# Transformer layer: normalised causal attention followed by a block-quantised gated feed-forward

A Trainium2 kernel in raw Bass, and a series of changes to it. Each change is traced through the code, then its result is given.

The kernel programs five engines by hand and orders them with counting semaphores; most targets carry an offset `ONE`, a batch index and a running count. For each batch, Vector and Pool normalise x tiles, PE transposes them into PSUM, and Scalar and Vector split each transposed tile into a high and a low float32r part. PE then projects queries, keys and values and walks eight head pairs, with Scalar taking exponentials, Pool adding them up and SP moving rows through DRAM scratch. Feed-forward weights are quantised in units beside the attention batches and stored to `wq`. The feed-forward then runs as a pipeline over row tiles: quantise x, gate and up matmuls, SiLU, quantise h, down matmul and residual add.

## The inputs

The reference program's inputs, by name, type and shape:

~~~text
L0_attn_x: float32 [8, 1024, 512]
L0_attn_W_attn: float32 [512, 1536]
L0_attn_b_attn: float32 [1536]
L0_attn_W_proj: float32 [512, 512]
L0_attn_b_proj: float32 [512]
L0_ffn_w_gate: float32 [1408, 512]
L0_ffn_w_up: float32 [1408, 512]
L0_ffn_w_down: float32 [512, 1408]
~~~

## The kernel

This version passes the check below. Parts that the changes do not touch are left out, as marked.

~~~python
from contextlib import ExitStack
import concourse.bass as bass
from concourse import mybir
P = 128
ALU = mybir.AluOpType
ACT = mybir.ActivationFunctionType
AX = mybir.AxisListType
F32 = mybir.dt.float32
F32R = mybir.dt.float32r
BF16 = mybir.dt.bfloat16
HEADS = 16
EPS = 1e-5
MASKED = -1e30
BLK = 16
ROUND = float(2 ** 22)
TIE = 1.0 - 2.0 ** -24
MIN_SCALE = 1e-12
class Memory:
    def __init__(self, nc):
        self.nc, self.top, self.start = nc, -(-nc.sbuf_base // 32) * 32, {}
    def after(self, name, shape, dt=F32):
        self.start[name] = self.top
# ... lines 23 to 27 left out
    def over(self, name, shape, dt, below, skip=0):
        return self.nc.alloc_sbuf_tensor_at(name, shape, dt, offset=self.start[below] + skip)
class Shared:
    pass
def attention(nc, ctx, banks, memory, shared, x, w_attn, b_attn, w_proj, b_proj, w_gate, w_up, w_down, qk_scratch, ones_scratch,
              inv_scratch, acc, wq):
    B, S, D = x.shape
    HD = D // HEADS
    KC = D // P
    ST = S // P
    HG = P // HD
    G = HEADS // HG
    PAIRS = HEADS // 2
    HP = 2 * HD
    QC = 512
    NQ = S // QC
    PER = QC // P
    NQK = 2 * G * NQ
    SCALE = float(HD) ** -0.5
    KS = 3 * HD
    KM = KS + 2
    PAIRED = 6
    PARTS = [[(range(h, h + 1), max(c * QC, kt * P), (c + 1) * QC - max(c * QC, kt * P))
              for c in reversed(range(NQ)) if (c + 1) * QC > kt * P for h in range(2)] for kt in range(PAIRED)]
    PARTS += [[(range(2), kt * P, (ST - kt) * P)] for kt in range(PAIRED, ST)]
    NPARTS = sum(len(parts) for parts in PARTS)
    PART0 = [sum(len(parts) for parts in PARTS[:kt]) for kt in range(ST + 1)]
    ST_RING, SLOTS, XR = 3, 4, 4
    RINGED = 5
# ... lines 57 to 60 left out
    PT_COLS = 2 * P * sum(ST - k for k in range(RINGED - 1))
    TAIL0 = {kt: 2 * P * sum(ST - k for k in range(RINGED, kt)) for kt in range(RINGED, ST)}
    TAIL = 2 * P * sum(ST - k for k in range(RINGED, ST))
    def summed(p):
        return ST if p < PAIRS - 2 else RINGED if p < PAIRS - 1 else 3
    SUM_ORDER = [*range(1, ST)]
    FREED = {0: 1, 1: 1, 2: 2, 3: 3, 4: 4}
    SUMS0 = [sum(summed(k) - 1 for k in range(p)) for p in range(PAIRS)]
    SUMS = SUMS0[-1] + summed(PAIRS - 1) - 1
    TILES = 2 * ST
    TILE = [(h, q) for h in range(2) for t in range(ST // 2) for q in (ST // 2 + t, ST // 2 - 1 - t)]
    STEPS = ["T MT T MT S0 S1 T P3 MT T MT S2 S3 T MT M2 M3",
# ... lines 73 to 79 left out
    VECTOR_STEPS = "R R R R R R R Y0 Y1 DEN R R R R R R INV MAX R R R"
    FLAT = " ".join(STEPS).split()
    EARLY = TILES - FLAT[:FLAT.index("MAX")].count("T")
    AHEAD_OF_ALL = 6
    AFTER_DEN = EARLY + FLAT[:FLAT.index("DEN")].count("T")
    PV_HERE = [int(step[1:]) for u in range(ST) for step in STEPS[u].split() if step[0] == "P" and int(step[1:]) < u]
    PV_LATER = [int(step[1:]) for u in range(ST) for step in STEPS[u].split() if step[0] == "P" and int(step[1:]) >= u]
    PV_AT = {kt: i for i, kt in enumerate(PV_HERE + PV_LATER)}
    def tile_of(n):
        return divmod(TILES + EARLY + n, TILES)
    assert FLAT.count("T") == TILES and sorted(PV_AT) == list(range(ST))
    assert PV_HERE[0] == 0 and (PV_HERE + PV_LATER)[-2:] == [ST - 2, ST - 1]
    AHEAD = 2 * NQ
    QK = [(g, r, c) for c in range(NQ) for g in range(AHEAD // 2) for r in range(2)]
    QK += [(g, r, c) for g in range(AHEAD // 2, G) for r in range(2) for c in range(NQ)]
    GROUP0 = max(i for i, (g, _, _) in enumerate(QK) if g == 0) + 1
    OUT = [*range(ST // 2, ST), *range(ST // 2)]
    PROJ = """QK0 QK1 QK2 T4 QK3 T5 V0 T6 V1 T7 V2 QK4 QK5 V3 V4 V5 QK6 QK7
              QK8 QK9 QK10 QK11 QK12 QK13 QK14 QK15 V6 V7""".split()
    PROJ = [(use.rstrip("0123456789"), int(use.lstrip("TQKV"))) for use in PROJ]
    DENSE = [use for use in PROJ if use[0] != "T"] + [("P", k) for k in range(ST)]
    DN = {use: i for i, use in enumerate(DENSE)}
    ND = len(DENSE)
    assert NQ == 2 and XR == PER and AHEAD == ST - XR and len(QK) == NQK and len(PROJ) == NQK + ST + ST - XR
    assert ND % 2 == 0
    F = w_gate.shape[0]
    FC = F // P
    UNITS = 3 * FC
    PER_BATCH = 4
    GATE, UP, DOWN = range(3)
    LEFT = [(UP, FC - 1), *((DOWN, u) for u in range(B - 1, FC))]
    REST = [(0, FC - B + 1, GATE, B - 1), (FC - B + 1, B - 1, UP, B - 1)]
    assert UNITS == B * PER_BATCH + 1 and D == KC * P and PER_BATCH == 4 and len(LEFT) == PER_BATCH + 1
    NB = D // BLK
    sb = memory.after
    def sem(name):
        return ctx.enter_context(nc.semaphore(name))
# ... lines 117 to 143 left out
    ps_s = banks.enter_context(nc.psum_tensor("ps_s", [P, S], F32))
    ps_st = banks.enter_context(nc.psum_tensor("ps_st", [P, ST_RING, 512], F32))
    ps_y = banks.enter_context(nc.psum_tensor("ps_y", [P, QC], F32))
    ps_dense = banks.enter_context(nc.psum_tensor("ps_dense", [P, 2, 512], F32))
# ... lines 148 to 197 left out
    ONE = 1
    LOOPED = [*x_in, bn_part, bn_tile, var_eps, rstd, normed, kept, d_full, t_full, t_hi, t_lo, qk_hi, qk_lo, *qk_out,
# ... lines 200 to 202 left out
    DMA = 16
    LOADS = 7
    LOADS_AFTER = {GROUP0 - 1: LOADS, 6: 1, 7: 1, 8: 1, 9: 1, 10: 2, 11: 1}
    POOL_W = 2
    def w_stage(k):
        return pt[:, k * 3 * D:(k + 1) * 3 * D]
# ... lines 209 to 211 left out
    def bank(kind, i):
        return ps_dense[:, DN[kind, i] % 2]
# ... lines 214 to 219 left out
    X_SUMS = (1, 3)
    SUMMED_IN = {p: max((k for k in range(p) if (k in X_SUMS) == (p in X_SUMS)), default=None) for p in range(PAIRS)}
    def sums(p, h):
        return both_sums(p)[:, h]
# ... lines 224 to 227 left out
    def by_tile(a):
        return a.rearrange("p (t n) -> p t n", n=P)
# ... lines 230 to 233 left out
    def parity_tiles(kt, s):
        return kt + (s - kt) % 2
    def exps_of_parity(kt, h, s):
        return by_tile(exps(kt)[:, h])[:, parity_tiles(kt, s) - kt::2]
# ... lines 238 to 240 left out
    def y_cols(kt, s):
        return slice(parity_tiles(kt, s) // 2 * P, QC)
# ... lines 243 to 246 left out
    def maxima_bank(p):
        return ps_s[:, 0:P] if p == 0 else ps_dense[:, 0, 0:P]
    def y_bank(p):
        return ps_dense[:, 1] if p % 2 == 0 else ps_y[:, :]
    def den_bank(p):
        return ps_dense[:, 0] if p < PAIRS - 1 else ps_s[:, 0:QC]
    NDEN = PAIRS - 1
    unit_space = [pt[:, i * 5 * D:(i + 1) * 5 * D].rearrange("p (a n) -> p a n", a=5) for i in range(2)]
    unit_scales = [pt[:, 10 * D + i * 3 * NB:10 * D + (i + 1) * 3 * NB].rearrange("p (a n) -> p a n", a=3) for i in range(2)]
    LINKS = 5
    def turn(b, i):
        return b * PER_BATCH + i
    def unit_of(b, rest, i):
# ... lines 260 to 267 left out
    def slot_turns(b, i):
        return b * (PER_BATCH // 2) + i // 2
    DOWN_READY = FC - 2
    PIECES_AT = [(), (), (0,), (1,), (2,), (3, 4), (5,), (6, 7)]
    def beside_projection(final):
        return (3, 4) if final else (2, 3)
    def filled(eng, b, kind, i):
        eng.wait_ge(d_full, ONE + b * ND + DN[kind, i] + 1)
    def x_bank(t, first=False):
        return ps_s[:, 0:D] if first and t == XR - 1 else ps_st[:, t % ST_RING]
    TWOS = [("QK", 8, 0), ("QK", 8, 2), ("QK", 9, 1), ("QK", 10, 0), ("QK", 10, 2), ("QK", 11, 1), ("QK", 12, 0), ("QK", 12, 2)]
    BESIDE = {at: [(0, 2 * i), (0, 2 * i + 1)] for i, at in enumerate(TWOS)}
    BESIDE["QK", 13, 1] = "MAX"
    for i, at in enumerate([("QK", 14, 1), ("QK", 15, 1), ("V", 6, 1)]):
        BESIDE[at] = [(1, 2 * i), (1, 2 * i + 1)]
    assert len(TWOS) * 2 == TILES and AHEAD_OF_ALL >= EARLY + FLAT[:FLAT.index("S0")].count("T")
    NEEDS = {("QK", i): (c + 1) * PER for i, (_, _, c) in enumerate(QK)}
    NEEDS.update({("V", t): t + 1 for t in range(ST)})
    def batches(eng, body):
        with eng.Fori(0, B - 1) as b:
            body(b, False)
        body(B - 1, True)
    def batches_in_line(body):
        for b in range(B):
            body(b, b == B - 1)
    def batches_and_rest_in_line(body):
        for first, end, matrix, unit in REST:
            for b in range(first, end):
                body(b, False, (matrix, unit - first))
        body(B - 1, True, None)
    def batches_and_rest(eng, body):
        for first, end, matrix, unit in REST:
            with eng.Fori(first, end) as b:
                body(b, False, (matrix, unit - first))
        body(B - 1, True, None)
    def sync(sp):
        for t in range(XR):
            sp.dma_start(xs[:, t], x[0, t * P:(t + 1) * P, :]).then_inc(x_in[t], DMA)
        for k in range(KC):
            sp.dma_start(w_stage(k), w_attn[k * P:(k + 1) * P, :]).then_inc(w_load[k], DMA)
# ... lines 308 to 322 left out
        def body(b, final, rest):
            for t in range(XR, ST):
                load_x(b, t)
            def load_unit(i):
                matrix, u = unit_of(b, rest, i)
                space = unit_space[i % 2][:, 0]
                if matrix == DOWN:
                    space = space.rearrange("p (r n) -> p r n", n=P)
                sp.dma_start(space, weights(matrix, u)).then_inc(q_in[i % 2], DMA)
            def store_unit(i):
                matrix, u = unit_of(b, rest, i)
                sp.wait_ge(q_lo, ONE + turn(b, i) + 1)
                for half in range(2):
                    sp.dma_start(wq[half, :, matrix * FC + u], unit_space[i % 2][:, 3 + half]).then_inc(q_out[i % 2], DMA)
# ... lines 337 to 339 left out
            def stack_loads(p):
# ... lines 341 to 345 left out
                return [(p, *load) for load in loads]
            def load(p, dst, src):
                sp.dma_start(dst.bitcast(F32), src).then_inc(stack_in[p % SLOTS], DMA)
            def maxima(p):
                sp.wait_ge(m_lo, ONE + b * PAIRS + p + 1)
                for j in range(2):
                    sp.dma_start(stack(p)[KS + j:KS + j + 1, 0:2].rearrange("o h (t n) -> o h t n", t=ST).bitcast(F32),
                                 mr[:, j].bitcast(F32)).then_inc(m_in, DMA)
# ... lines 354 to 357 left out
            for i, (g, r, c) in enumerate(QK):
                sp.wait_ge(qk_lo, ONE + b * NQK + i + 1)
                sp.dma_start(qk_scratch[r, :, g, :, c * QC:(c + 1) * QC].rearrange("l p n -> p l n"),
                             stage[:, i % 2].bitcast(F32)).then_inc(qk_out[i % 2], DMA)
                if i == GROUP0 - 1:
                    sent = sp.snap(ONE + b * (NQK // 2) * DMA + GROUP0 // 2 * DMA)
                    for h in range(2):
                        sp.wait_ge(qk_out[h], sent)
                if i == GROUP0 - 1 and final:
                    sp.wait_ge(q_q, ONE + turn(b, 0) + 1)
                    load_unit(2)
                for _ in range(LOADS_AFTER.get(i, 0)):
                    load(*waiting.pop(0))
                if i == 6:
                    store_unit(0)
                if i == 7:
                    store_unit(1)
                if i == 11 and final:
                    store_unit(2)
                if i == NQK - 2:
                    maxima(0)
            assert not waiting
            later = stack_loads(2) + stack_loads(3)
            sp.wait_ge(v_done, ONE + b * ST + ST)
            load(*later.pop(LOADS - 1))
            sent = sp.snap(ONE + b * (NQK // 2) * DMA + (NQK // 2) * DMA)
            for h in range(2):
                sp.wait_ge(qk_out[h], sent)
            late = later[-4:]
            for args in later[:-4]:
                load(*args)
            def den_rows(p):
                sp.wait_ge(den_copy, ONE + b * NDEN + p + 1)
                for r in range(2 * 2):
                    rows = QC // den.shape[1]
                    sp.dma_start(den[r * rows:(r + 1) * rows, :],
                                 dn[r * HD:r * HD + 1].rearrange("o (a k) -> o a k", k=den.shape[1])).then_inc(den_in, DMA)
            def inverses(p):
                sp.wait_ge(inverted, ONE + b * NDEN + p + 1)
                sp.dma_start(inv_scratch.rearrange("h (a k) -> (h a) k", k=den.shape[1]), inv[:, :]).then_inc(inv_out, DMA)
            def spread(p):
                sp.wait_ge(inv_out, ONE + b * NDEN * DMA + (p + 1) * DMA)
                for r in range(2 * 2):
                    sp.dma_start(ob[r * HD:(r + 1) * HD, 0],
                                 inv_scratch[r // 2, r % 2 * QC:(r % 2 + 1) * QC].unsqueeze(0).to_broadcast([HD, QC]))\
                      .then_inc(inv_in, DMA)
            for p in range(PAIRS):
                if p:
                    den_rows(p - 1)
                    inverses(p - 1)
                if p + 1 < PAIRS:
                    maxima(p + 1)
                if p == 0:
                    for args in late:
                        load(*args)
                else:
                    spread(p - 1)
                if p == PAIRS - 3:
                    sp.wait_ge(den_full, ONE + b * PAIRS + X_SUMS[-1] + 1)
                    if final:
                        shared.load_first(sp)
                    else:
                        for t in range(XR):
                            load_x(b + 1, t)
                if p + SLOTS < PAIRS:
                    sp.wait_ge(st_exp, ONE + b * PAIRS * NPARTS + (p + 1) * NPARTS)
                    for args in stack_loads(p + SLOTS):
                        load(*args)
            sp.wait_ge(den_full, ONE + b * PAIRS + PAIRS)
            for i in beside_projection(final):
                load_unit(i)
            if final:
                shared.load_second(sp)
                sp.wait_ge(o_sum, ONE + b * ST + ST - 1)
                for half in range(2):
                    for u in range(DOWN_READY):
                        sp.dma_start(shared.wd[:, half, u].bitcast(F32), wq[half, :, 2 * FC + u]).then_inc(wd_in, DMA)
        batches_and_rest(sp, body)
    def gpsimd(pool):
        pool.memset(ident[:, :], 0.0)
# ... lines 438 to 450 left out
        def inv_std(b, t, n=1):
            pool.wait_ge(bn_tile, ONE + b * ST + t + n)
            var = mv[:, t:t + n, 1]
            nc.gpsimd.tensor_tensor(var, var, eps[:, :].to_broadcast([P, n]), ALU.add).then_inc(var_eps, n)
            pool.wait_ge(var_eps, ONE + b * ST + t + n)
            nc.gpsimd.tensor_tensor(var, var, mhalf[:, :].to_broadcast([P, n]), ALU.pow).then_inc(rstd, n)
        inv_std(0, 0, XR)
        pool.wait_ge(w_hi, POOL_W + 1)
        nc.gpsimd.tensor_tensor(wa[:, 1, POOL_W], w_stage(POOL_W), wa[:, 0, POOL_W].bitcast(F32),
                                ALU.subtract).then_inc(w_lo_pool, 1)
        def body(b, final):
            for t in range(XR, ST):
                inv_std(b, t)
            def x_and_bias(t):
                pool.wait_ge(res_in[t % 2], ONE + b * (ST // 2) * DMA + (t // 2 + 1) * DMA)
                nc.gpsimd.tensor_tensor(res[:, t % 2], res[:, t % 2], bp[:, :], ALU.add).then_inc(o_res, 1)
            def sum_up(p, kt):
                pool.wait_ge(st_exp, ONE + b * PAIRS * NPARTS + p * NPARTS + PART0[kt + 1])
                if kt > 1:
                    pool.wait_ge(summed_up, ONE + b * SUMS + SUMS0[p] + kt - 1)
                both = both_sums(p)
                cols = slice(kt * P, S)
                if kt == 1:
                    nc.gpsimd.tensor_tensor(both[:, :, cols], exps(0)[:, :, cols], exps(1), ALU.add).then_inc(summed_up, 1)
                else:
                    nc.gpsimd.tensor_tensor(both[:, :, cols], both[:, :, cols], exps(kt), ALU.add).then_inc(summed_up, 1)
            for i in range(2):
                pool.wait_ge(qk_out[i], ONE + b * (NQK // 2) * DMA + (NQK // 2) * DMA)
            for p in range(PAIRS):
                if p == PAIRS - 1 and not final:
                    inv_std(b + 1, 0, XR)
                if SUMMED_IN[p] is not None:
                    pool.wait_ge(den_full, ONE + b * PAIRS + SUMMED_IN[p] + 1)
                for kt in SUM_ORDER[:summed(p) - 1]:
                    sum_up(p, kt)
            pool.wait_ge(bias_sum, 1)
            for t in range(ST):
                x_and_bias(t)
        batches(pool, body)
    def vector(dve):
        def stats(b, t):
            dve.wait_ge(x_in[t % XR], ONE + b * (ST // XR) * DMA + (t // XR + 1) * DMA)
            nc.vector.bn_stats(st6[:, t % 2], xs[:, t % XR]).then_inc(bn_part, 1)
            if t == 0:
                dve.wait_ge(kept, ONE + b)
            dve.wait_ge(bn_part, ONE + b * ST + t + 1)
            nc.vector.memset(carrier[:, :], 0.0)
            nc.vector.bn_aggr(mv[:, t], st6[:, t % 2]).then_inc(bn_tile, 1)
        def norm(b, t):
            dve.wait_ge(rstd, ONE + b * ST + t + 1)
            nc.vector.tensor_scalar(xs[:, t % XR], xs[:, t % XR], mv[:, t, 0:1], mv[:, t, 1:2],
                                    ALU.subtract, ALU.mult).then_inc(normed, 1)
        def low_of_x(b, t, first=False):
            dve.wait_ge(t_hi, ONE + b * ST + t + 1)
            cols = slice(t * P, (t + 1) * P)
            nc.vector.tensor_tensor(arena[:, 1, :, cols], x_bank(t, first).rearrange("p (k n) -> p k n", k=KC),
                                    arena[:, 0, :, cols].bitcast(F32), ALU.subtract).then_inc(t_lo, 1)
        def low_of_w(k):
            dve.wait_ge(w_hi, k + 1)
            nc.vector.tensor_tensor(wa[:, 1, k], w_stage(k), wa[:, 0, k].bitcast(F32), ALU.subtract).then_inc(w_lo, 1)
        for t in range(XR):
            stats(0, t)
        for t in range(XR):
            norm(0, t)
        for k in range(POOL_W):
            low_of_w(k)
        dve.wait_ge(bv_load, DMA)
        dve.wait_ge(consts, 2)
        for k in range(KC):
            nc.vector.tensor_scalar(yt[:, k, 0:P], ident[:, :], 0.0, bvc[:, k:k + 1], ALU.mult, ALU.add).then_inc(bias_cols, 1)
        for k in range(POOL_W + 1, KC):
            low_of_w(k)
        for t in range(XR):
            low_of_x(0, t, first=True)
        dve.wait_ge(b_load, 2 * DMA)
        dve.wait_ge(bias_full, 1)
        nc.vector.tensor_tensor(bp[:, :], ps_y[:, :], bp[:, :], ALU.add).then_inc(bias_sum, 1)
        def body(b, final):
            def row_max(p, n):
                h, q = TILE[n]
                dve.wait_ge(s_full, ONE + b * PAIRS * TILES + p * TILES + n + 1)
                nc.vector.tensor_reduce(mx[:, h * ST + q:h * ST + q + 1], scores_bank(p, n)[:, 0:(q + 1) * P], axis=AX.X,
                                        op=ALU.max, negate=True).then_inc(s_max, 1)
            def split_max(p):
                dve.wait_ge(m_full, ONE + b * PAIRS + p + 1)
# ... lines 536 to 540 left out
            def copy_den(p):
                if p == 0:
                    dve.wait_ge(o_out[0], ONE + b * (ST // 2) * DMA)
                else:
                    dve.wait_ge(y_div, ONE + b * PAIRS * 2 + p * 2)
                dve.wait_ge(den_full, ONE + b * PAIRS + p + 1)
                nc.vector.tensor_copy(dn, den_bank(p)).then_inc(den_copy, 1)
            def invert(p):
                dve.wait_ge(den_in, ONE + b * NDEN * 4 * DMA + (p + 1) * 4 * DMA)
                nc.vector.reciprocal(inv[:, :], den[:, :]).then_inc(inverted, 1)
            def invert_last():
                dve.wait_ge(y_div, ONE + b * PAIRS * 2 + (PAIRS - 1) * 2)
                dve.wait_ge(den_full, ONE + b * PAIRS + PAIRS)
                nc.vector.reciprocal(dn, den_bank(PAIRS - 1)).then_inc(last_inverted, 1)
            def divide(p, halves=(0, 1)):
# ... lines 556 to 565 left out
            def add(k):
                if k >= 2:
                    dve.wait_ge(o_out[k % 2], ONE + b * (ST // 2) * DMA + (k // 2) * DMA)
                elif k == 0:
                    dve.wait_ge(y_div, ONE + b * PAIRS * 2 + PAIRS * 2)
                dve.wait_ge(o_res, ONE + b * ST + k + 1)
                filled(dve, b, "P", k)
                nc.vector.tensor_tensor(ob[:, k % 2], bank("P", k), res[:, k % 2], ALU.add).then_inc(o_sum, 1)
# ... lines 574 to 608 left out
            def low_of_unit(i):
                n = turn(b, i)
                dve.wait_ge(q_out[i % 2], ONE + slot_turns(b, i) * 2 * DMA)
                dve.wait_ge(q_hi, ONE + n + 1)
                nc.vector.tensor_tensor(unit_space[i % 2][:, 4].bitcast(F32R), ps_y[:, :], unit_space[i % 2][:, 3],
                                        ALU.subtract).then_inc(q_lo, 1)
# ... lines 615 to 698 left out
                if k == 3:
                    round_unit(two)
                if k == 4:
                    low_of_unit(one)
                if k == 6:
                    low_of_unit(two)
        batches_in_line(body)
    def scalar(act):
        act.dma_start(bvc[:, :], b_attn[2 * D:3 * D].rearrange("(g p) -> p g", p=P),
                      allow_slow_non_contiguous=True).then_inc(bv_load, DMA)
        for k in range(KC):
            act.wait_ge(w_load[k], DMA)
            nc.scalar.activation(wa[:, 0, k], w_stage(k), ACT.Copy).then_inc(w_hi, 1)
        def high_of_x(b, t, first=False):
            act.wait_ge(t_full, ONE + b * ST + t + 1)
            nc.scalar.activation(arena[:, 0, :, t * P:(t + 1) * P],
                                 x_bank(t, first).rearrange("p (k n) -> p k n", k=KC), ACT.Copy).then_inc(t_hi, 1)
        for t in range(XR):
            high_of_x(0, t, first=True)
        act.wait_ge(b_load, 2 * DMA)
        def body(b, final, rest):
            def magnitudes(i):
                n = turn(b, i)
                act.wait_ge(q_t, ONE + n + 1)
                nc.scalar.activation(unit_space[i % 2][:, 2], unit_space[i % 2][:, 1], ACT.Abs, scale=ROUND).then_inc(q_abs, 1)
            def high_of_unit(i):
                n = turn(b, i)
                act.wait_ge(q_out[i % 2], ONE + slot_turns(b, i) * 2 * DMA)
                act.wait_ge(q_full, ONE + n + 1)
                nc.scalar.activation(unit_space[i % 2][:, 3].bitcast(F32R), ps_y[:, :], ACT.Copy).then_inc(q_hi, 1)
            def store_unit(i):
                matrix, u = unit_of(b, rest, i)
                act.wait_ge(q_lo, ONE + turn(b, i) + 1)
                for half in range(2):
                    act.dma_start(wq[half, :, matrix * FC + u], unit_space[i % 2][:, 3 + half]).then_inc(q_out[i % 2], DMA)
            for kind, i in PROJ:
# ... lines 735 to 751 left out
                nc.scalar.activation(stage[:, i % 2, 0].bitcast(F32R), bank("QK", i), ACT.Identity,
                                     bias=bqk[:, r * G + g:r * G + g + 1]).then_inc(qk_hi, 1)
            def load(k):
                t = OUT[k]
                act.wait_ge(o_sum, ONE + b * ST + max(k - 1, 0))
                act.dma_start(res[:, k % 2], x[b, t * P:(t + 1) * P, :]).then_inc(res_in[k % 2], DMA)
            for i in range(2):
                act.wait_ge(q_out[i], ONE + (slot_turns(b, 2 + i) + (i == 0 and final)) * 2 * DMA)
            if final:
                act.wait_ge(v_done, ONE + b * ST + ST)
                act.wait_ge(qk_lo, ONE + b * NQK + NQK)
            for p in range(PAIRS):
                for kt in range(ST):
                    if kt == RINGED - 1:
                        act.wait_ge(pv_done, ONE + b * PAIRS * ST + p * ST + PV_AT[1] + 1)
                        act.wait_ge(summed_up, ONE + b * SUMS + SUMS0[p] + FREED[1])
                    elif kt < RINGED and p:
                        last = RINGED - 1 if kt == 1 else kt
                        act.wait_ge(pv_done, ONE + b * PAIRS * ST + (p - 1) * ST + PV_AT[last] + 1)
                        act.wait_ge(summed_up, ONE + b * SUMS + SUMS0[p - 1] + FREED[last])
                    if kt == RINGED:
                        if p:
                            act.wait_ge(den_full, ONE + b * PAIRS + p)
                            act.wait_ge(pv_done, ONE + b * PAIRS * ST + p * ST)
                        else:
                            act.wait_ge(o_sum, ONE + b * ST)
                            act.wait_ge(o_out[1], ONE + b * (ST // 2) * DMA)
                            for i in range(2):
                                act.wait_ge(qk_out[i], ONE + b * (NQK // 2) * DMA + (NQK // 2) * DMA)
                        nc.scalar.activation(both_sums(p)[:, :, 0:P], exps(0)[:, :, 0:P], ACT.Copy).then_inc(first_sums, 1)
                    for i, (heads, q, n) in enumerate(PARTS[kt]):
                        w = p * NPARTS + PART0[kt] + i
# ... lines 784 to 793 left out
            if final:
                shared.abs_first(act)
            act.wait_ge(den_full, ONE + b * PAIRS + PAIRS)
            for k in range(2):
                load(k)
# ... lines 799 to 804 left out
            for k, t in enumerate(OUT):
                act.wait_ge(o_sum, ONE + b * ST + k + 1)
                act.dma_start(acc[b, t * P:(t + 1) * P, :], ob[:, k % 2]).then_inc(o_out[k % 2], DMA)
                if k + 2 < ST:
# ... lines 809 to 814 left out
                    high_of_unit(one)
                if k == 5:
                    high_of_unit(two)
                if k == 6:
                    store_unit(one)
            store_unit(two)
        batches_and_rest_in_line(body)
    def tensor(pe):
        pe.wait_ge(consts, 2)
        def transpose_x(b, t, first=False):
            pe.wait_ge(t_lo, ONE + b * ST + (0 if first else max(t - ST_RING + 1, 0)))
            pe.wait_ge(normed, ONE + b * ST + t + 1)
            for k in range(KC):
                last = nc.tensor.transpose(x_bank(t, first)[:, k * P:(k + 1) * P], xs[:, t % XR, k * P:(k + 1) * P],
                                           ident[:, :])
            last.then_inc(t_full, 1)
        for t in range(XR):
            transpose_x(0, t, first=True)
        pe.wait_ge(p_load, DMA)
        for k in range(KC):
            pe.wait_ge(bias_cols, k + 1)
            last = nc.tensor.matmul(ps_y[:, :], yt[:, k, 0:P], wp[:, k, :], start=k == 0, stop=k == KC - 1)
        last.then_inc(bias_full, 1)
        pe.wait_ge(w_lo, KC - 1)
        pe.wait_ge(w_lo_pool, 1)
        def body(b, final):
            def emptied(kind, i):
                n = DN[kind, i] - 2
                if n < 0:
                    if b:
                        pe.wait_ge(o_sum, ONE + (b - 1) * ST + ST + n + 1)
                    return
                k, j = DENSE[n]
                s, per = {"QK": (qk_lo, NQK), "V": (v_done, ST), "P": (o_sum, ST)}[k]
                pe.wait_ge(s, ONE + b * per + j + 1)
            def beside(use, third):
                tiles = BESIDE.get((*use, third), ())
# ... lines 852 to 889 left out
            def maxima(p):
                pe.wait_ge(s_max, ONE + b * PAIRS * TILES + (p + 1) * TILES)
                nc.tensor.transpose(maxima_bank(p), mx[:, :], ident[:, :]).then_inc(m_full, 1)
# ... lines 893 to 900 left out
            def transposed_scores(p, kt, i):
# ... lines 902 to 905 left out
                if w == ST_RING - 1:
                    pe.wait_ge(s_max, ONE + b * PAIRS * TILES + TILES + AHEAD_OF_ALL)
                pe.wait_ge(st_exp, ONE + b * PAIRS * NPARTS + max(w - ST_RING + 1, 0))
                diagonal = q == kt * P
                for j, h in enumerate(heads):
# ... lines 911 to 914 left out
            def mask_transposed(p, kt, i):
                heads, _, n = PARTS[kt][i]
                w = p * NPARTS + PART0[kt] + i
                if len(heads) == 1:
                    nc.tensor.matmul(ps_st[:, w % ST_RING, 0:P], causal[:, :], identb[:, :], start=False,
                                     stop=True).then_inc(st_full, 1)
                else:
                    nc.tensor.matmul(ps_st[:, w % ST_RING, 0:2 * n].rearrange("p (h n) -> p h n", h=2)[:, :, 0:P], causal[:, :],
                                     identb[:, :].unsqueeze(1).to_broadcast([P, 2, P]), start=False, stop=True).then_inc(st_full, 1)
            def times_v(p, kt):
                if kt == 0 and p == 0:
# ... lines 926 to 931 left out
                        continue
                    for h in range(2):
                        last = nc.tensor.matmul(by_tile(y_bank(p)[y_rows(h, s), y_cols(kt, s)]), v_head(kt, p, h),
                                                exps_of_parity(kt, h, s), start=kt == 0, stop=kt == ST - 2 + s)
                last.then_inc(pv_done, 1)
            def denominators(p):
                pe.wait_ge(summed_up, ONE + b * SUMS + SUMS0[p] + summed(p) - 1)
                pe.wait_ge(first_sums, ONE + b * PAIRS + p + 1)
                if p + 2 < PAIRS:
                    pe.wait_ge(s_max, ONE + b * PAIRS * TILES + (p + 2) * TILES + AFTER_DEN // 2 * 2)
                for s in range(2):
                    for h in range(2):
                        last = nc.tensor.matmul(by_tile(den_bank(p)[y_rows(h, s)]), ones[:, :], by_tile(sums(p, h))[:, s::2],
                                                start=True, stop=summed(p) == ST)
                for kt in range(summed(p), ST):
                    for s in range(2):
                        if parity_tiles(kt, s) >= ST:
                            continue
                        for h in range(2):
                            last = nc.tensor.matmul(by_tile(den_bank(p)[y_rows(h, s), y_cols(kt, s)]), ones[:, :],
                                                    exps_of_parity(kt, h, s), start=False, stop=kt == ST - 2 + s)
                last.then_inc(den_full, 1)
            split = 0
            for use in PROJ:
# ... lines 956 to 960 left out
                if NEEDS[use] > split:
                    split = NEEDS[use]
                    pe.wait_ge(t_lo, ONE + b * ST + split)
                if kind == "QK":
                    g, r, c = QK[i]
# ... lines 966 to 1046 left out
    def projected(eng):
        eng.wait_ge(o_sum, ONE + B * ST)
# ... lines 1049 to 1054 left out
def feed_forward(nc, ctx, memory, shared, x, F, acc, wq, out):
    N, D = x.shape
    KC, FC = D // P, F // P
    NT = N // P
    CH = [(f, min(512, F - f)) for f in range(0, F, 512)]
    TR = [(f, min(8, FC - f)) for f in range(0, FC, 8)]
    assert len(CH) == 3 and len(TR) == 2
    X_AT = FC * 3 * 2 // 3
    DMA = 16
    def sem(name):
        return ctx.enter_context(nc.semaphore(name))
# ... lines 1066 to 1084 left out
    ps = ctx.enter_context(nc.psum_tensor("f_ps", [P, 3, 2, 512], F32))
    ps_o = ctx.enter_context(nc.psum_tensor("f_ps_o", [P, D], F32))
    ps_h = ctx.enter_context(nc.psum_tensor("f_ps_h", [P, 512], F32))
    SLOT = [0, 1, 0]
# ... lines 1089 to 1104 left out
    LINKS = 5
# ... lines 1106 to 1128 left out
    PIECES = [(0, 0, 5), (0, 5, 5), (0, 10, 5), (0, 15, 7), (1, 0, 2), (1, 2, 8), (1, 10, 8), (1, 18, 4)]
    DOWN_LOADS = 2 * (FC - 2) + 2
# ... lines 1131 to 1162 left out
    def load_first(sp):
        shared.x_read(sp)
        sp.dma_start(xt[:, :], x[0:P, :]).then_inc(x_in, DMA)
    def load_second(sp):
        sp.wait_ge(x_t, 1)
        sp.dma_start(xt[:, :], x[P:2 * P, :]).then_inc(x_in, DMA)
    shared.load_first, shared.load_second = load_first, load_second
    def quantise_x(dve, t):
        dve.wait_ge(x_in, t * DMA + DMA)
        if not isinstance(t, int) or t:
            dve.wait_ge(xt_lo, t)
        nc.vector.tensor_scalar(xd[:, :], xt[:, :], norm_stats[:, bass.ds(t, 1), 0], norm_stats[:, bass.ds(t, 1), 1],
                                ALU.subtract, ALU.mult).then_inc(x_n, 1)
        dve.wait_ge(x_n, t + 1)
        quantise(x_chain, t * LINKS, xd[:, :], xq[:, :], xd[:, :], xa[:, :], xsc, x_t, x_abs, t + 1,
                 (x_d, t + 1, x_q))
    def low_of_x(dve, t):
        dve.wait_ge(xt_hi, t + 1)
        nc.vector.tensor_tensor(xqt[:, 1], ps[:, 2, 0].rearrange("p (k n) -> p k n", k=KC),
                                xqt[:, 0].bitcast(F32), ALU.subtract).then_inc(xt_lo, 1)
    def vector(dve):
# ... lines 1184 to 1187 left out
        def quantise_last_h(n, aside):
            f, k = TR[n]
            cols, of_scales = slice(f * P, (f + k) * P), slice(f * P // BLK, (f + k) * P // BLK)
            quantise(h_chain, (NT - 1 + n) * LINKS, h[:, cols], ht[:, cols], hd[:, cols], ha[:, cols], hs[:, :, of_scales],
                     h_t, h_abs, NT + n, (h_d, NT + n, h_q), aside=aside)
        def times_up(t, c):
            f, n = CH[c]
            dve.wait_ge(s_done, t * 3 + c + 1)
            nc.vector.tensor_tensor(h[:, f:f + n], silu[:, c, 0:n], ps[:, SLOT[c], 1, 0:n],
                                    ALU.mult).then_inc(h_mul, 1)
        def low_of_h(t, n):
            f, k = TR[n]
            dve.wait_ge(ht_hi, t * 2 + n + 1)
            slot = ht_bank(n)[:, 0:k * P].rearrange("p (k n) -> p k n", k=k)
            nc.vector.tensor_tensor(hqt[:, 1, f:f + k], slot, hqt[:, 0, f:f + k].bitcast(F32),
                                    ALU.subtract).then_inc(ht_lo, 1)
        def add(t):
            dve.wait_ge(a_in, t * DMA + DMA)
            dve.wait_ge(o_full, t + 1)
            if not isinstance(t, int) or t:
                dve.wait_ge(o_out, t * DMA)
            nc.vector.tensor_tensor(ot[:, :], ps_o[:, :], at[:, :], ALU.add).then_inc(o_add, 1)
        def step(t, first=False, second=False, last=False):
            if not first:
                quantise_h(t - 1)
            else:
                quantise_x(dve, t + 1)
                shared.all_quantised(dve)
            times_up(t, 0)
            times_up(t, 1)
            if not first and not second:
                add(t - 2)
            if not first:
                low_of_h(t - 1, 0)
                low_of_h(t - 1, 1)
            if not last:
                if not first:
                    quantise_x(dve, t + 1)
                times_up(t, 2)
                low_of_x(dve, t + 1)
        step(0, first=True)
        step(1, second=True)
        with dve.Fori(2, NT - 1) as t:
            step(t)
        step(NT - 1, last=True)
        dve.wait_ge(h_mul, NT * 3 - 1)
        quantise_last_h(0, lambda: times_up(NT - 1, 2))
        dve.wait_ge(h_mul, NT * 3)
        def between():
            add(NT - 2)
            low_of_h(NT - 1, 0)
        quantise_last_h(1, between)
        low_of_h(NT - 1, 1)
        add(NT - 1)
    shared.quantise_first = lambda dve: quantise_x(dve, 0)
    shared.low_of_first = lambda dve: low_of_x(dve, 0)
    def abs_x(act, t):
        act.wait_ge(x_t, t + 1)
        nc.scalar.activation(xa[:, :], xq[:, :], ACT.Abs, scale=ROUND).then_inc(x_abs, 1)
    def high_of_x(act, t):
        act.wait_ge(xt_full, t + 1)
        nc.scalar.activation(xqt[:, 0], ps[:, 2, 0].rearrange("p (k n) -> p k n", k=KC), ACT.Copy).then_inc(xt_hi, 1)
    shared.abs_first = lambda act: abs_x(act, 0)
    shared.high_of_first = lambda act: high_of_x(act, 0)
    def scalar(act):
        def abs_h(t):
            act.wait_ge(h_t, t + 1)
            nc.scalar.activation(ha[:, :], ht[:, :], ACT.Abs, scale=ROUND).then_inc(h_abs, 1)
        def silu_of(t, c):
            f, n = CH[c]
            act.wait_ge(gu_full, t * 3 + c + 1)
            nc.scalar.activation(silu[:, c, 0:n], ps[:, SLOT[c], 0, 0:n], ACT.Silu).then_inc(s_done, 1)
        def high_of_h(t, n):
            f, k = TR[n]
            act.wait_ge(ht_full, t * 2 + n + 1)
            slot = ht_bank(n)[:, 0:k * P].rearrange("p (k n) -> p k n", k=k)
            nc.scalar.activation(hqt[:, 0, f:f + k], slot, ACT.Copy).then_inc(ht_hi, 1)
        def step(t, first=False, last=False):
            if not first:
                abs_h(t - 1)
            else:
                abs_x(act, t + 1)
            silu_of(t, 0)
            silu_of(t, 1)
            if not first:
                high_of_h(t - 1, 0)
                high_of_h(t - 1, 1)
            if not first and not last:
                abs_x(act, t + 1)
            silu_of(t, 2)
            if not last:
                high_of_x(act, t + 1)
        step(0, first=True)
        with act.Fori(1, NT - 1) as t:
            step(t)
        step(NT - 1, last=True)
        for n, (f, k) in enumerate(TR):
            act.wait_ge(h_t, NT + n)
            cols = slice(f * P, (f + k) * P)
            nc.scalar.activation(ha[:, cols], ht[:, cols], ACT.Abs, scale=ROUND).then_inc(h_abs, 1)
        high_of_h(NT - 1, 0)
        high_of_h(NT - 1, 1)
    def transpose_x(pe, t):
        pe.wait_ge(x_q, t + 1)
        for k in range(KC):
            last = nc.tensor.transpose(ps[:, 2, 0, k * P:(k + 1) * P], xq[:, k * P:(k + 1) * P], ident[:, :])
        last.then_inc(xt_full, 1)
    shared.transpose_first = lambda pe: transpose_x(pe, 0)
    def tensor(pe):
        def transpose_h(t, n):
            f, k = TR[n]
            for i in range(k):
                last = nc.tensor.transpose(ht_bank(n)[:, i * P:(i + 1) * P], ht[:, (f + i) * P:(f + i + 1) * P], ident[:, :])
            last.then_inc(ht_full, 1)
# ... lines 1302 to 1307 left out
                                            wgu[:, b, gu * FC + f // P:gu * FC + (f + n) // P, k * P:(k + 1) * P],
                                            start=i == 0, stop=i == len(terms) - 1)
            last.then_inc(gu_full, 1)
        def down(t, next_x=False, last_tile=False):
            terms = [(k, a, b) for k in range(FC) for a, b in ((0, 0), (0, 1), (1, 0))]
            for i, (k, a, b) in enumerate(terms):
                if last_tile and (k, a, b) == (TR[1][0] * 2 // 3, 0, 0):
                    pe.wait_ge(h_q, NT + 1)
                    transpose_h(NT - 1, 1)
                if last_tile and (k, a, b) == (TR[1][0], 0, 0):
                    pe.wait_ge(ht_lo, NT * 2)
                if next_x and i == X_AT:
                    transpose_x(pe, t + 2)
                last = nc.tensor.matmul(ps_o[:, :], hqt[:, a, k], wd[:, b, k], start=i == 0, stop=i == len(terms) - 1)
            last.then_inc(o_full, 1)
        def step(t, first=False, second=False, last=False):
            pe.wait_ge(xt_lo, t + 1)
            if first:
                pe.wait_ge(shared.wgu_in, len(PIECES) * DMA)
            else:
                pe.wait_ge(h_mul, t * 3)
            gate_up(t, 0)
            gate_up(t, 1)
            if second:
                shared.projected(pe)
            if not first:
                pe.wait_ge(h_q, t)
                transpose_h(t - 1, 0)
                transpose_h(t - 1, 1)
            pe.wait_ge(h_mul, t * 3 + 1)
            gate_up(t, 2)
            if first:
                transpose_x(pe, t + 1)
            else:
                pe.wait_ge(ht_lo, t * 2)
                if second:
                    pe.wait_ge(shared.wd_in, DOWN_LOADS * DMA)
                else:
                    pe.wait_ge(o_add, t - 1)
                down(t - 1, next_x=not last)
        step(0, first=True)
        step(1, second=True)
        with pe.Fori(2, NT - 1) as t:
            step(t)
        step(NT - 1, last=True)
        pe.wait_ge(h_q, NT)
        transpose_h(NT - 1, 0)
        pe.wait_ge(ht_lo, NT * 2 - 1)
        pe.wait_ge(o_add, NT - 1)
        down(NT - 1, last_tile=True)
    return sync, vector, scalar, tensor
def layer(nc, x, w_attn, b_attn, w_proj, b_proj, w_gate, w_up, w_down, out):
    B, S, D = x.shape
    groups = D // P
    with ExitStack() as ctx:
        qk_scratch = nc.dram_tensor("qk_scratch", (2, 2, groups, P, S), F32).ap()
        ones_scratch = nc.dram_tensor("ones_scratch", (2, S), F32).ap()
        inv_scratch = nc.dram_tensor("inv_scratch", (2, S), F32).ap()
        acc = nc.dram_tensor("acc_scratch", (B, S, D), F32).ap()
        wq = nc.dram_tensor("wq_scratch", (2, P, 3 * (w_gate.shape[0] // P), D), F32).ap()
# ... lines 1368 to 1393 left out
_INS = ["L0_attn_x", "L0_attn_W_attn", "L0_attn_b_attn", "L0_attn_W_proj", "L0_attn_b_proj",
        "L0_ffn_w_gate", "L0_ffn_w_up", "L0_ffn_w_down"]
def kernel(**inputs):
# ... lines 1397 to 1402 left out
    for name in _INS:
        a = _np.ascontiguousarray(inputs[name])
        arrays[f"in_{name}"] = a
        args.append(nc.dram_tensor(f"in_{name}", a.shape, _mybir.dt.from_np(a.dtype), kind="ExternalInput").ap())
    shape = tuple(inputs["L0_attn_x"].shape)
    args.append(nc.dram_tensor("out_0", shape, _mybir.dt.float32, kind="ExternalOutput").ap())
# ... lines 1409 to 1412 left out
~~~

## The check

Each version is built for the chip and then run in the instruction-level simulator with its race detector on. The run must end, and the outputs must be finite and agree with the reference within bounds. A version can fail by a data race (a PSUM bank conflict among them), a semaphore race, a deadlock, NaN or inf, wrong values, a read of memory that it has not written, or a refusal by the build. The simulator fills memory that was never written with NaN and refuses most reads of bytes that still belong to an earlier tile.

## Change 1, to the kernel above

This one passes the check and is taken as given; a later change starts from it.

~~~diff
--- before.py
+++ after.py
@@ -273,8 +273,8 @@
         return (3, 4) if final else (2, 3)
     def filled(eng, b, kind, i):
         eng.wait_ge(d_full, ONE + b * ND + DN[kind, i] + 1)
-    def x_bank(t, first=False):
-        return ps_s[:, 0:D] if first and t == XR - 1 else ps_st[:, t % ST_RING]
+    def x_bank(t):
+        return ps_st[:, t % ST_RING]
     TWOS = [("QK", 8, 0), ("QK", 8, 2), ("QK", 9, 1), ("QK", 10, 0), ("QK", 10, 2), ("QK", 11, 1), ("QK", 12, 0), ("QK", 12, 2)]
     BESIDE = {at: [(0, 2 * i), (0, 2 * i + 1)] for i, at in enumerate(TWOS)}
     BESIDE["QK", 13, 1] = "MAX"
@@ -500,10 +500,10 @@
             dve.wait_ge(rstd, ONE + b * ST + t + 1)
             nc.vector.tensor_scalar(xs[:, t % XR], xs[:, t % XR], mv[:, t, 0:1], mv[:, t, 1:2],
                                     ALU.subtract, ALU.mult).then_inc(normed, 1)
-        def low_of_x(b, t, first=False):
+        def low_of_x(b, t):
             dve.wait_ge(t_hi, ONE + b * ST + t + 1)
             cols = slice(t * P, (t + 1) * P)
-            nc.vector.tensor_tensor(arena[:, 1, :, cols], x_bank(t, first).rearrange("p (k n) -> p k n", k=KC),
+            nc.vector.tensor_tensor(arena[:, 1, :, cols], x_bank(t).rearrange("p (k n) -> p k n", k=KC),
                                     arena[:, 0, :, cols].bitcast(F32), ALU.subtract).then_inc(t_lo, 1)
         def low_of_w(k):
             dve.wait_ge(w_hi, k + 1)
@@ -521,7 +521,7 @@
         for k in range(POOL_W + 1, KC):
             low_of_w(k)
         for t in range(XR):
-            low_of_x(0, t, first=True)
+            low_of_x(0, t)
         dve.wait_ge(b_load, 2 * DMA)
         dve.wait_ge(bias_full, 1)
         nc.vector.tensor_tensor(bp[:, :], ps_y[:, :], bp[:, :], ALU.add).then_inc(bias_sum, 1)
@@ -709,12 +709,12 @@
         for k in range(KC):
             act.wait_ge(w_load[k], DMA)
             nc.scalar.activation(wa[:, 0, k], w_stage(k), ACT.Copy).then_inc(w_hi, 1)
-        def high_of_x(b, t, first=False):
+        def high_of_x(b, t):
             act.wait_ge(t_full, ONE + b * ST + t + 1)
             nc.scalar.activation(arena[:, 0, :, t * P:(t + 1) * P],
-                                 x_bank(t, first).rearrange("p (k n) -> p k n", k=KC), ACT.Copy).then_inc(t_hi, 1)
+                                 x_bank(t).rearrange("p (k n) -> p k n", k=KC), ACT.Copy).then_inc(t_hi, 1)
         for t in range(XR):
-            high_of_x(0, t, first=True)
+            high_of_x(0, t)
         act.wait_ge(b_load, 2 * DMA)
         def body(b, final, rest):
             def magnitudes(i):
@@ -821,15 +821,15 @@
         batches_and_rest_in_line(body)
     def tensor(pe):
         pe.wait_ge(consts, 2)
-        def transpose_x(b, t, first=False):
-            pe.wait_ge(t_lo, ONE + b * ST + (0 if first else max(t - ST_RING + 1, 0)))
+        def transpose_x(b, t):
+            pe.wait_ge(t_lo, ONE + b * ST + max(t - ST_RING + 1, 0))
             pe.wait_ge(normed, ONE + b * ST + t + 1)
             for k in range(KC):
-                last = nc.tensor.transpose(x_bank(t, first)[:, k * P:(k + 1) * P], xs[:, t % XR, k * P:(k + 1) * P],
+                last = nc.tensor.transpose(x_bank(t)[:, k * P:(k + 1) * P], xs[:, t % XR, k * P:(k + 1) * P],
                                            ident[:, :])
             last.then_inc(t_full, 1)
         for t in range(XR):
-            transpose_x(0, t, first=True)
+            transpose_x(0, t)
         pe.wait_ge(p_load, DMA)
         for k in range(KC):
             pe.wait_ge(bias_cols, k + 1)
@@ -1233,10 +1233,8 @@
         dve.wait_ge(h_mul, NT * 3 - 1)
         quantise_last_h(0, lambda: times_up(NT - 1, 2))
         dve.wait_ge(h_mul, NT * 3)
-        def between():
-            add(NT - 2)
-            low_of_h(NT - 1, 0)
-        quantise_last_h(1, between)
+        quantise_last_h(1, lambda: add(NT - 2))
+        low_of_h(NT - 1, 0)
         low_of_h(NT - 1, 1)
         add(NT - 1)
     shared.quantise_first = lambda dve: quantise_x(dve, 0)
@@ -1311,9 +1309,6 @@
         def down(t, next_x=False, last_tile=False):
             terms = [(k, a, b) for k in range(FC) for a, b in ((0, 0), (0, 1), (1, 0))]
             for i, (k, a, b) in enumerate(terms):
-                if last_tile and (k, a, b) == (TR[1][0] * 2 // 3, 0, 0):
-                    pe.wait_ge(h_q, NT + 1)
-                    transpose_h(NT - 1, 1)
                 if last_tile and (k, a, b) == (TR[1][0], 0, 0):
                     pe.wait_ge(ht_lo, NT * 2)
                 if next_x and i == X_AT:
@@ -1350,8 +1345,9 @@
         with pe.Fori(2, NT - 1) as t:
             step(t)
         step(NT - 1, last=True)
-        pe.wait_ge(h_q, NT)
-        transpose_h(NT - 1, 0)
+        for n in range(2):
+            pe.wait_ge(h_q, NT + n)
+            transpose_h(NT - 1, n)
         pe.wait_ge(ht_lo, NT * 2 - 1)
         pe.wait_ge(o_add, NT - 1)
         down(NT - 1, last_tile=True)
~~~

## Change 2, to the kernel above

~~~diff
--- before.py
+++ after.py
@@ -709,12 +709,12 @@
         for k in range(KC):
             act.wait_ge(w_load[k], DMA)
             nc.scalar.activation(wa[:, 0, k], w_stage(k), ACT.Copy).then_inc(w_hi, 1)
-        def high_of_x(b, t, first=False):
+        def high_of_x(b, t):
             act.wait_ge(t_full, ONE + b * ST + t + 1)
             nc.scalar.activation(arena[:, 0, :, t * P:(t + 1) * P],
-                                 x_bank(t, first).rearrange("p (k n) -> p k n", k=KC), ACT.Copy).then_inc(t_hi, 1)
+                                 x_bank(t).rearrange("p (k n) -> p k n", k=KC), ACT.Copy).then_inc(t_hi, 1)
         for t in range(XR):
-            high_of_x(0, t, first=True)
+            high_of_x(0, t)
         act.wait_ge(b_load, 2 * DMA)
         def body(b, final, rest):
             def magnitudes(i):
~~~

The change removes the `first` argument from Scalar's `high_of_x` alone, so its startup calls always read the `ps_st` ring. Two things are to be checked: whether the bank `high_of_x` reads for tile `XR - 1` is the one `transpose_x` filled, and whether `arena[:, 0]` and the bank `low_of_x` subtracts it from hold the same tile.

`transpose_x(0, 3, first=True)` writes `ps_s[:, 0:D]`, while Scalar's fourth `high_of_x` reads `ps_st[:, 3 % ST_RING]`, bank 0, which tile 0 filled. Its only wait is `t_full` at 5, and PE's four startup transposes wait for `t_lo` only at `ONE`, so Scalar gets there with no count from Vector later than the `normed` counts. Vector's `low_of_x(0, 0)` reads the same bank 0 and waits for `t_hi` at 2, the end of Scalar's first `high_of_x`. That says nothing of the fourth.

One `ps_st` slot is 512 fp32 columns, a whole 2 KiB bank, on all 128 partitions. The Trainium skill's page "PSUM — Partial Sum Buffer" counts two engines on one bank and quadrant as a collision, reads against reads included. The two reads are unordered, so they conflict.

For the second place, tile 3's columns of `arena[:, 0]` receive tile 0's high part, and `low_of_x(0, 3)` subtracts that from tile 3 in `ps_s`. The halves disagree. This second fault comes three subtractions later on Vector, so the bank conflict is met first.

Verdict: it fails with a data race.

Result: the version failed with a data race.

~~~text
PsumBankConflict: PSUM bank conflict (core 0): DVE READ(ps_st) and the earlier Activation READ(ps_st) both use PSUM bank 2, partitions 0-31, and nothing orders them: the earlier instruction is Activation instruction #9 and engine DVE is only synchronized with Activation instructions through #6. Two engines may not access one 2048-byte PSUM bank within the same 32-partition quadrant at the same time, reads included and whether or not their bytes overlap (here partitions 0-127 on Activation and 0-127 on DVE): the bank is one single-ported RAM per partition and the hardware does not arbitrate. On trn2 the NEFF runs to completion and NRT reports TRAINIUM_NC_ERROR_TYPE_PSUM_COLLISION (NRT_EXEC_COMPLETED_WITH_ERR, code 1004), a colliding read can return corrupted data and a colliding Activation or DVE write is mostly dropped; measured for every pairing of a PE write, an Activation read or write and a DVE read or write in one block, clean across quadrants and across banks. Order the two with a semaphore wait, or put them on different banks. (neuron-cc's scheduler fences such pairs, in a pass concourse does not run; Tile serializes the accesses to each PSUM bank.)
[cut]
~~~

## Change 3, on top of change 1

~~~diff
--- before.py
+++ after.py
@@ -818,7 +818,7 @@
                 if k == 6:
                     store_unit(one)
             store_unit(two)
-        batches_and_rest_in_line(body)
+        batches_and_rest(act, body)
     def tensor(pe):
         pe.wait_ge(consts, 2)
         def transpose_x(b, t):
@@ -835,14 +835,12 @@
             pe.wait_ge(bias_cols, k + 1)
             last = nc.tensor.matmul(ps_y[:, :], yt[:, k, 0:P], wp[:, k, :], start=k == 0, stop=k == KC - 1)
         last.then_inc(bias_full, 1)
-        pe.wait_ge(w_lo, KC - 1)
-        pe.wait_ge(w_lo_pool, 1)
+        pe.wait_ge(w_lo, KC)
         def body(b, final):
             def emptied(kind, i):
                 n = DN[kind, i] - 2
                 if n < 0:
-                    if b:
-                        pe.wait_ge(o_sum, ONE + (b - 1) * ST + ST + n + 1)
+                    pe.wait_ge(o_sum, ONE + b * ST)
                     return
                 k, j = DENSE[n]
                 s, per = {"QK": (qk_lo, NQK), "V": (v_done, ST), "P": (o_sum, ST)}[k]
@@ -935,7 +933,7 @@
                                                 exps_of_parity(kt, h, s), start=kt == 0, stop=kt == ST - 2 + s)
                 last.then_inc(pv_done, 1)
             def denominators(p):
-                pe.wait_ge(summed_up, ONE + b * SUMS + SUMS0[p] + summed(p) - 1)
+                pe.wait_ge(summed_up, ONE + b * SUMS + p * (ST - 1) + summed(p) - 1)
                 pe.wait_ge(first_sums, ONE + b * PAIRS + p + 1)
                 if p + 2 < PAIRS:
                     pe.wait_ge(s_max, ONE + b * PAIRS * TILES + (p + 2) * TILES + AFTER_DEN // 2 * 2)
~~~

The change runs Scalar's batches in hardware loops, replaces two weight waits with `w_lo` at `KC`, simplifies `emptied`, and rewrites the `summed_up` target in `denominators`. Two things are to be checked: whether `p * (ST - 1)` equals the additions counted before every pair `p`, and whether `w_lo` reaches `KC` and covers the part of `wa` that Pool writes.

`summed(p)` is 8 for pairs 0 to 5, 5 for pair 6 and 3 for pair 7, so `SUMS0[7]` is 42 + 4 = 46 and `SUMS` is 48. `p * (ST - 1)` agrees up to pair 6 but gives 49 for pair 7, whose target becomes `ONE + b * SUMS` + 51, past the batch's 48 additions. That is a fault, yet `denominators` runs only inside PE's `body`.

`KC` is 4, since `high_of_x` splits a bank of 512 columns into blocks of 128. Vector calls `low_of_w` for 0 and 1 in `range(POOL_W)` and for 3 in `range(POOL_W + 1, KC)`, three increments of `w_lo`. Block 2 is Pool's and raises `w_lo_pool`, which PE no longer awaits. So `pe.wait_ge(w_lo, KC)` asks for 4 and the count ends at 3.

PE stops there, ahead of `body`. No matmul fills `bank("QK", 0)`, so Scalar cannot raise `qk_hi`, Vector cannot split the block, and SP stays at its `qk_lo` wait. Vector's `low_of_w` calls are all spent, so the fourth increment has no source and every engine stands still.

Verdict: it deadlocks.

Result: the version deadlocked.

~~~text
DeadlockException: Deadlock detected!
simulate(): machine quiescent with 20 timeline(s) still parked — deadlock:
  core 0 I-10381: parked on SemWait { wait: SyncWait { sync_type: semaphore, id: 110, ant_name: Some("a_w_lo"), wait_mode: sem_ge_imm, wait_value: Some(4), wait_reg: None }, receive_overhead_ns: 12 }
  core 0 I-1391: parked on SemWait { wait: SyncWait { sync_type: semaphore, id: 118, ant_name: Some("a_bn_tile"), wait_mode: sem_ge_reg, wait_value: None, wait_reg: Some("Pool_tmp_1388") }, receive_overhead_ns: 35 }
  core 0 I-1393: parked on DeviceAcquire { device: Engine { engine: Pool, component: WAIT_STAGE }, role: OTHER, parts: DeviceParts { mask: 65535, mode: 0 } }
  core 0 I-1395: parked on DeviceAcquire { device: Engine { engine: Pool, component: WAIT_STAGE }, role: OTHER, parts: DeviceParts { mask: 65535, mode: 0 } }
[cut]
~~~

## Change 4, to the kernel above

~~~diff
--- before.py
+++ after.py
@@ -510,19 +510,20 @@
             nc.vector.tensor_tensor(wa[:, 1, k], w_stage(k), wa[:, 0, k].bitcast(F32), ALU.subtract).then_inc(w_lo, 1)
         for t in range(XR):
             stats(0, t)
+        for k in range(2):
+            low_of_w(k)
         for t in range(XR):
             norm(0, t)
-        for k in range(POOL_W):
-            low_of_w(k)
-        dve.wait_ge(bv_load, DMA)
+        low_of_w(2)
+        dve.wait_ge(b_load, 3 * DMA)
         dve.wait_ge(consts, 2)
         for k in range(KC):
             nc.vector.tensor_scalar(yt[:, k, 0:P], ident[:, :], 0.0, bvc[:, k:k + 1], ALU.mult, ALU.add).then_inc(bias_cols, 1)
-        for k in range(POOL_W + 1, KC):
-            low_of_w(k)
-        for t in range(XR):
-            low_of_x(0, t, first=True)
-        dve.wait_ge(b_load, 2 * DMA)
+        for t in range(2):
+            low_of_x(0, t)
+        low_of_w(3)
+        for t in range(2, XR):
+            low_of_x(0, t)
         dve.wait_ge(bias_full, 1)
         nc.vector.tensor_tensor(bp[:, :], ps_y[:, :], bp[:, :], ALU.add).then_inc(bias_sum, 1)
         def body(b, final):
@@ -702,20 +703,18 @@
                     low_of_unit(one)
                 if k == 6:
                     low_of_unit(two)
-        batches_in_line(body)
+        batches(dve, body)
     def scalar(act):
-        act.dma_start(bvc[:, :], b_attn[2 * D:3 * D].rearrange("(g p) -> p g", p=P),
-                      allow_slow_non_contiguous=True).then_inc(bv_load, DMA)
         for k in range(KC):
             act.wait_ge(w_load[k], DMA)
             nc.scalar.activation(wa[:, 0, k], w_stage(k), ACT.Copy).then_inc(w_hi, 1)
-        def high_of_x(b, t, first=False):
+        def high_of_x(b, t):
             act.wait_ge(t_full, ONE + b * ST + t + 1)
             nc.scalar.activation(arena[:, 0, :, t * P:(t + 1) * P],
-                                 x_bank(t, first).rearrange("p (k n) -> p k n", k=KC), ACT.Copy).then_inc(t_hi, 1)
+                                 x_bank(t).rearrange("p (k n) -> p k n", k=KC), ACT.Copy).then_inc(t_hi, 1)
         for t in range(XR):
-            high_of_x(0, t, first=True)
-        act.wait_ge(b_load, 2 * DMA)
+            high_of_x(0, t)
+        act.wait_ge(b_load, 3 * DMA)
         def body(b, final, rest):
             def magnitudes(i):
                 n = turn(b, i)
@@ -764,7 +763,7 @@
                 for kt in range(ST):
                     if kt == RINGED - 1:
                         act.wait_ge(pv_done, ONE + b * PAIRS * ST + p * ST + PV_AT[1] + 1)
-                        act.wait_ge(summed_up, ONE + b * SUMS + SUMS0[p] + FREED[1])
+                        act.wait_ge(summed_up, ONE + b * SUMS + p * (ST - 1) + FREED[1])
                     elif kt < RINGED and p:
                         last = RINGED - 1 if kt == 1 else kt
                         act.wait_ge(pv_done, ONE + b * PAIRS * ST + (p - 1) * ST + PV_AT[last] + 1)
~~~

The change reorders Vector's startup, loops its batches, removes Scalar's `bvc` load, raises two `b_load` targets, drops `first` from Vector's and Scalar's startup x calls, and rewrites a `summed_up` target. Two things are to be checked: whether `high_of_x` and `low_of_x` read tile `XR - 1` where `transpose_x` puts it, and whether `bvc` is loaded and `b_load` reaches `3 * DMA`.

PE still calls `transpose_x(0, t, first=True)` and puts tile 3 in `ps_s`, while `high_of_x` and `low_of_x` now read `ps_st[:, 0]`: a fault. That bank was filled by tile 0, so Scalar's read clashes with nothing until Vector's `low_of_x(0, 0)`. The deleted `bvc` transfer has no replacement in the diff, though `bvc[:, k:k + 1]` is still read and the `b_load` target rises from 32 to 48: a second fault. On Vector both follow `low_of_w(2)`.

`low_of_w(2)` writes `wa[:, 1, 2]`. `POOL_W` is 2, and Pool still writes `wa[:, 1, POOL_W]`. Each waits for `w_hi` at 3, so one Scalar count releases both. Vector's `norm` calls wait for `rstd`, which Pool raises before its subtraction. Pool's last wait on Vector before its subtraction is `bn_tile` at 5, raised by `stats` before `low_of_w(2)`. Vector raises `w_lo` and Pool `w_lo_pool`, and neither waits for the other's. Two engines write the same 3 * D = 1536 columns with no order between them.

Verdict: it fails with a data race.

Result: the version failed with a data race.

~~~text
RaceCondition: Single-core race (core 0)
WRITE(wa_50) without proper synchronization with prior op WRITE(wa_50) which is DVE instruction #19, but this WRITE is only synchronized with DVE instructions through #12.
Prior Instruction I-2000 : DVE TensorTensor wait:S[a_w_hi]>=3 out=[dt.float32r@wa_50_set+9216:[[12288, 128], [1, 1536]]] in=[dt.float32@pt_55_set+3072:[[6656, 128], [1, 1536]], dt.float32@wa_50_set+3072:[[12288, 128], [1, 1536]]] op=AluOpType.subtract  update:S[a_w_lo]++1
Current Instruction I-1380 :  PL TensorTensor wait:S[a_w_hi]>=3 out=[dt.float32r@wa_50_set+9216:[[12288, 128], [1, 1536]]] in=[dt.float32@pt_55_set+3072:[[6656, 128], [1, 1536]], dt.float32@wa_50_set+3072:[[12288, 128], [1, 1536]]] op=AluOpType.subtract  update:S[a_w_lo_pool]++1
~~~
